# Sync-queue pacing of the y_in prefetch at the start of the final hop of each batch half

A Trainium2 kernel in raw Bass, reviewed for correctness before it was run.

## The reference

~~~python
import numpy as np
import jax
import jax.numpy as jnp
def _softmax(x, axis=-1):
    return jax.nn.softmax(x, axis=axis)
def _gelu(x):
    return jax.nn.gelu(x, approximate=True)
def _silu(x):
    return jax.nn.silu(x)
def _sigmoid(x):
    return jax.nn.sigmoid(x)
def _layernorm(x, axis=-1, eps=1e-5):
    m = jnp.mean(x, axis=axis, keepdims=True)
    v = jnp.var(x, axis=axis, keepdims=True)
    return (x - m) / jnp.sqrt(v + eps)
def _scatter_add(tgt, idx, src, axis=0):
    return tgt.at[idx].add(src)
def _segment_sum(src, seg, n):
    return jax.ops.segment_sum(src, seg, n)
kernel_name = 'mk_adj_preln_d1_adj_128_31e29c'
def setup_inputs(seed: int = 0):
    np.random.seed(seed)
    _w = jnp.asarray
    def _rec_inputs():
        import jax
        import jax.numpy as jnp
        _gk = jax.random.key(seed)
        x = -0.0002928 + 1 * jax.random.normal(jax.random.fold_in(_gk, 1), (8, 2048, 128), jnp.float32)
        _a = jax.random.bernoulli(jax.random.fold_in(_gk, 2), 0.00195312, (2048, 2048))
        _a = jnp.logical_or(_a, jnp.swapaxes(_a, -1, -2))
        _a = jnp.logical_or(_a, jnp.eye(2048, dtype=bool))
        _af = _a.astype(jnp.float32)
        _af = _af * jax.random.uniform(jax.random.fold_in(_gk, 3), (2048, 2048), jnp.float32, 0.05, 0.0846872)
        adj = _af
        return x, adj
    x, adj = _rec_inputs()
    def _L0_gnn_setup():
        import jax, jax.numpy as jnp
        import numpy as np
        from jax import lax
        CONV_ORDER = 3
        def _chebyshev(adj, x, order):
            def step(carry, _):
                nxt = jnp.einsum('ij,bjc->bic', adj, carry)
                return (nxt, nxt)
            _, xs = lax.scan(step, x, None, length=order)
            return jnp.moveaxis(xs, 0, -1)
        key = jax.random.key(seed)
        k1, k2, k3, k4 = jax.random.split(key, 4)
        B, E, C_in, C_out, K, n_adjs = (8, 4096, 128, 128, CONV_ORDER, 2)
        x_1 = jax.random.normal(k1, (B, E, C_in), dtype=jnp.float32)
        adj0 = jax.random.normal(k2, (E, E), dtype=jnp.float32) / np.sqrt(E)
        adj1 = jax.random.normal(k3, (E, E), dtype=jnp.float32) / np.sqrt(E)
        kdim = K * n_adjs + 1
        std = 1.414 * np.sqrt(2.0 / float((C_in + C_out) * kdim))
        weight_1 = std * jax.random.normal(k4, (C_in, C_out, kdim), dtype=jnp.float32)
        return {'x_1': x_1, 'adj0': adj0, 'adj1': adj1, 'weight_1': weight_1}
    _L0_gnn_all = _L0_gnn_setup()
    _L0_gnn_in = {k: v for k, v in _L0_gnn_all.items() if k in ('weight_1', )}
    del _L0_gnn_all
    return {
        "x": x,
        "adj": adj,
        "L0_gnn_weight_1": _L0_gnn_in["weight_1"],
    }
def reference(x, adj, L0_gnn_weight_1):
    import jax
    import jax.numpy as jnp
    def _L0_gnn_ref(x_1, adj0, adj1, weight_1):
        import jax, jax.numpy as jnp
        import numpy as np
        from jax import lax
        CONV_ORDER = 3
        def _chebyshev(adj, x, order):
            def step(carry, _):
                nxt = jnp.einsum('ij,bjc->bic', adj, carry)
                return (nxt, nxt)
            _, xs = lax.scan(step, x, None, length=order)
            return jnp.moveaxis(xs, 0, -1)
        parts = [x_1[..., None], _chebyshev(adj0, x_1, CONV_ORDER), _chebyshev(adj1, x_1, CONV_ORDER)]
        x_all = jnp.concatenate(parts, axis=3)
        y_1 = jnp.einsum('bnik,iok->bno', x_all, weight_1)
        return y_1
    h = jnp.maximum(_layernorm(x, axis=-1), 0.0)
    x = x + _L0_gnn_ref(h, adj, adj, L0_gnn_weight_1)
    return x
_drawn_inputs = setup_inputs
def setup_inputs(seed=0):
    import zlib
    import numpy as np
    out = dict(_drawn_inputs(seed))
    spreads = {}
    factors = {}
    for name, (base, spread) in spreads.items():
        noise = np.random.default_rng([zlib.crc32(name.encode()), seed]).standard_normal(out[name].shape)
        drawn = base * np.exp(spread * noise) if base else spread * noise
        out[name] = jnp.asarray(drawn.astype(out[name].dtype))
    for name, factor in factors.items():
        out[name] = (out[name] * factor).astype(out[name].dtype)
    return out
~~~

## The kernel before

This version failed with a data race:

~~~text
RaceCondition: Single-core race (core 0)
READ(y_in) without proper synchronization with prior op WRITE(y_in) that updates y_landed1 to 272, but this READ only waited on y_landed1 >= 256. The prior op is SDMA packets on HWDGE queue of SP (qSPDynamicHW) engines 0,1,2,3,4,5,6,7,8,9,10,11,12,13,14,15 (#121 on engine 0).
Prior Instruction I-266 :  SP DMACopy out=[dt.float32@y_in_set+512:[[1024, 128], [1, 512]], R64[SP_bcreg0_lo:SP_bcreg0_hi]] in=[dt.float32@y_spill_set:R[SP_tmp_264][[1536, 128], [1, 512]], R64[SP_bcreg0_lo:SP_bcreg0_hi]] queue=qSPDynamicHW mode=Copy oob_is_err=True cce_op=AluOpType.bypass single_packet=False ant_dge_precooked=True  update:S[y_landed1]+=16
Current Instruction I-2714 : DVE TensorTensor wait:S[u_ready]>=R[DVE_tmp_2689] out=[dt.float32@u_sum_set:[[512, 128], [1, 512]]] in=[dt.float32@ps_hop1_set:[[512, 128], [1, 512]], dt.float32@y_in_set+512:[[1024, 128], [1, 512]]] op=AluOpType.add  update:S[summed1]++1
~~~

~~~python
from contextlib import ExitStack
import concourse.bass as bass
import concourse.mybir as mybir
P = 128
B, N, C = 8, 2048, 128
NB = N // P
HB = B // 2
W = HB * C
PW = W // 2
TERMS = 4
HOPS = 3
STAGES = 2 * HOPS
PAIRS = NB // 2
CH = NB * P // 2
EPS = 1e-5
F32 = mybir.dt.float32
F32R = mybir.dt.float32r
ALU = mybir.AluOpType
ACT = mybir.ActivationFunctionType
def build(nc, x, adj, weight, out):
    ctx = ExitStack()
    with ctx:
        def sb(name, shape, dt=F32):
            return ctx.enter_context(nc.sbuf_tensor(name, shape, dt))
        def pb(name, shape):
            return ctx.enter_context(nc.psum_tensor(name, shape, F32))
        def sem(name):
            return ctx.enter_context(nc.semaphore(name))
        def sems(name):
            return [sem(f"{name}{slot}") for slot in range(2)]
        spill = nc.dram_tensor("y_spill", [2 * NB, P, 3 * W], F32, kind="Internal").ap()
        u_hi = sb("u_hi", [P, 2, NB, W], F32R)
        u_lo = sb("u_lo", [P, 2, NB, W], F32R)
        a_raw = sb("a_raw", [P, 2, CH])
        a_hi = sb("a_hi", [P, 2, NB * P], F32R)
        a_lo = sb("a_lo", [P, 2, NB * P], F32R)
        y_in = sb("y_in", [P, 2, W])
        x_res = sb("x_res", [P, 2, W])
        u_sum = sb("u_sum", [P, W])
        x_in = sb("x_in", [P, 2, W])
        x_norm = sb("x_norm", [P, 2, PW])
        ht_hi = sb("ht_hi", [P, 2, PW], F32R)
        ht_lo = sb("ht_lo", [P, 2, PW], F32R)
        y_out = sb("y_out", [P, 2, 3 * W])
        v_hi = sb("v_hi", [P, TERMS * C], F32R)
        v_lo = sb("v_lo", [P, TERMS * C], F32R)
        ident = sb("ident", [P, P])
        bn = sb("bn", [P, 2, 6])
        mean_var = sb("mean_var", [P, 2, 2, 2])
        std = sb("std", [P, 2, 2])
        rstd = sb("rstd", [P, 2])
        eps = sb("eps", [P, 1])
        w_raw = y_out[:, 0, :]
        ps_hop = [pb(f"ps_hop{s}", [P, W]) for s in range(2)]
        ps_turn = [pb(f"ps_turn{s}", [P, 512]) for s in range(2)]
        ps_proj = [pb(f"ps_proj{s}", [P, 2, TERMS * C]) for s in range(2)]
        w_landed = sem("w_landed")
        w_summed = sem("w_summed")
        v_hi_ready = sem("v_hi_ready")
        v_ready = sem("v_ready")
        ident_zero = sem("ident_zero")
        ident_ready = sem("ident_ready")
        eps_ready = sem("eps_ready")
        x_landed = sems("x_landed")
        x_used = sems("x_used")
        bn_ready = sem("bn_ready")
        stats_ready = sems("stats_ready")
        std_ready = sems("std_ready")
        rstd_ready = sem("rstd_ready")
        norm_ready = sems("norm_ready")
        turned = sems("turned")
        ht_hi_ready = sems("ht_hi_ready")
        ht_ready = sems("ht_ready")
        projected = sems("projected")
        proj_hi_ready = sems("proj_hi_ready")
        proj_ready = sems("proj_ready")
        spilled = sems("spilled")
        a_landed = sems("a_landed")
        a_hi_ready = sems("a_hi_ready")
        a_ready = sems("a_ready")
        hop_done = sems("hop_done")
        y_landed = sems("y_landed")
        res_landed = sems("res_landed")
        summed = sems("summed")
        u_hi_ready = sem("u_hi_ready")
        u_ready = sem("u_ready")
        out_ready = sems("out_ready")
        stored = sem("stored")
        def final(s):
            return s % HOPS == HOPS - 1
        def inner_before(s):
            return NB * (s - s // HOPS)
        def ds(start, size):
            return bass.ds(start, size)
        def rows(tensor, copy, ib):
            return tensor[:, copy, ds(ib, 1), :].rearrange("p a w -> p (a w)")
        def pair_rows(tensor, copy, ib, w):
            return tensor[:, copy, ds(ib, 1), w * PW:(w + 1) * PW].rearrange("p a (b c) -> p (a b) c", b=2)
        def pair_terms(v, w):
            return y_out[:, v, :].rearrange("p (k q b c) -> p k q b c", k=3, q=2, b=2)[:, :, w]
        block = ctx.enter_context(nc.Block())
        @block.sync
        def _(sp):
            def load_x(unit, v, turn):
                if not (isinstance(turn, int) and turn == 0):
                    sp.wait_ge(x_used[v], 2 * turn)
                sp.dma_start(x_in[:, v, :], x[ds(unit, 1), :, :].rearrange("a p w -> (a p) w")
                             ).then_inc(x_landed[v], 16)
            def load_a(ib, u, turn):
                for c in range(2):
                    if turn is not None:
                        sp.wait_ge(a_ready[u], 2 * turn + c + 1)
                    sp.dma_start(a_raw[:, c, :],
                                 adj[ds(ib, 1), :, c * CH:(c + 1) * CH].rearrange("a p w -> (a p) w")
                                 ).then_inc(a_landed[c], 16)
            def load_y(s, ib, u):
                k = HOPS - 1 - s % HOPS
                unit = NB * (s // HOPS) + ib
                sp.dma_start(y_in[:, u, :],
                             spill[ds(unit, 1), :, k * W:(k + 1) * W].rearrange("a p w -> (a p) w")
                             ).then_inc(y_landed[u], 16)
                if final(s):
                    sp.dma_start(x_res[:, u, :], x[ds(unit, 1), :, :].rearrange("a p w -> (a p) w")
                                 ).then_inc(res_landed[u], 16)
            sp.dma_start(w_raw[:, 0:7 * C], weight).then_inc(w_landed, 16)
            load_x(0, 0, 0)
            load_x(1, 1, 0)
            load_a(0, 0, None)
            with sp.Fori(0, PAIRS) as i:
                for v in range(2):
                    load_x(2 * i + 2 + v, v, i + 1)
            for s in range(STAGES):
                n0 = PAIRS * s
                proj = s == HOPS - 1
                if s % HOPS == 0:
                    for v in range(2):
                        sp.wait_ge(spilled[v], 16 * PAIRS * (s // HOPS + 1))
                if s == 0:
                    load_y(s, 0, 0)
                def turn(i, last):
                    n = n0 + i
                    for u in range(2):
                        if u == 0:
                            nxt = (s, 2 * i + 1)
                        elif not last:
                            nxt = (s, 2 * i + 2)
                        elif s < STAGES - 1:
                            nxt = (s + 1, 0)
                        else:
                            break
                        load_a(nxt[1], u, n)
                        if nxt[0] % HOPS == 0 and nxt[0] != s:
                            for v in range(2):
                                sp.wait_ge(spilled[v], 16 * PAIRS * (nxt[0] // HOPS + 1))
                        if final(s) and s == nxt[0]:
                            sp.wait_ge(out_ready[1 - u], PAIRS * (s // HOPS) + i + u)
                        elif not (u == 0 and isinstance(n, int) and n == 0):
                            sp.wait_ge(summed[1 - u], n + u)
                        load_y(*nxt, 1 - u)
                        if proj and not last:
                            load_x(NB + 2 * i + 2 + u, u, PAIRS + i + 1)
                with sp.Fori(0, PAIRS - 1) as i:
                    turn(i, False)
                turn(PAIRS - 1, True)
        @block.gpsimd
        def _(pool):
            nc.gpsimd.memset(ident[:], 0.0).then_inc(ident_zero, 1)
            nc.gpsimd.memset(eps[:], EPS).then_inc(eps_ready, 1)
            pool.wait_ge(ident_zero, 1)
            nc.gpsimd.affine_select(out=ident[:], in_=ident[:], compare_op=ALU.not_equal, fill=1.0,
                                    base=0, pattern=[[-1, P]], channel_multiplier=1
                                    ).then_inc(ident_ready, 1)
            def store_y(unit, v):
                for w in range(2):
                    pool.wait_ge(proj_hi_ready[w], unit + 1)
                pool.dma_start(spill[ds(unit, 1), :, :].rearrange("a p w -> (a p) w"),
                               y_out[:, v, :]).then_inc(spilled[v], 16)
            def store_out(unit, u, m):
                pool.wait_ge(out_ready[u], m + 1)
                pool.dma_start(out[ds(unit, 1), :, :].rearrange("a p w -> (a p) w"),
                               u_sum[:]).then_inc(stored, 16)
            with pool.Fori(0, PAIRS) as i:
                for v in range(2):
                    store_y(2 * i + v, v)
            with pool.Fori(0, PAIRS) as i:
                for v in range(2):
                    store_out(2 * i + v, v, i)
                    store_y(NB + 2 * i + v, v)
            with pool.Fori(0, PAIRS) as i:
                for v in range(2):
                    store_out(NB + 2 * i + v, v, PAIRS + i)
            pool.wait_ge(stored, 16 * 2 * NB)
        @block.tensor
        def _(pe):
            def turn_pair(w, unit):
                pe.wait_ge(norm_ready[w], unit + 1)
                pe.wait_ge(ht_ready[w], unit)
                for b in range(2):
                    last = nc.tensor.transpose(ps_turn[w][:, b * P:(b + 1) * P],
                                               x_norm[:, w, b * C:(b + 1) * C], ident[:])
                last.then_inc(turned[w], 1)
            def project(w, unit):
                pe.wait_ge(ht_ready[w], unit + 1)
                pe.wait_ge(proj_ready[w], unit)
                for b in range(2):
                    cols = slice(b * P, (b + 1) * P)
                    for n, (h, v) in enumerate(((ht_hi, v_lo), (ht_hi, v_hi), (ht_lo, v_hi))):
                        last = nc.tensor.matmul(ps_proj[w][:, b, :], h[:, w, cols], v[:],
                                                start=n == 0, stop=n == 2)
                last.then_inc(projected[w], 1)
            def hop(s, u, n):
                r = s % 2
                pe.wait_ge(summed[u], n)
                for jb in range(NB):
                    if jb in (0, NB // 2):
                        pe.wait_ge(a_ready[u], 2 * n + 1 + jb // (NB // 2))
                    if jb in (0, NB - 2, NB - 1):
                        rows = NB - 2 if jb == 0 else jb + 1
                        if s % HOPS:
                            pe.wait_ge(u_ready, inner_before(s) - NB + rows)
                        elif jb == 0:
                            for w in range(2):
                                pe.wait_ge(proj_ready[w], NB * (s // HOPS + 1))
                    cols = slice(jb * P, (jb + 1) * P)
                    nc.tensor.matmul(ps_hop[u][:], a_hi[:, u, cols], u_lo[:, r, jb, :],
                                     start=jb == 0, stop=False)
                    nc.tensor.matmul(ps_hop[u][:], a_hi[:, u, cols], u_hi[:, r, jb, :],
                                     start=False, stop=False)
                    last = nc.tensor.matmul(ps_hop[u][:], a_lo[:, u, cols], u_hi[:, r, jb, :],
                                            start=False, stop=jb == NB - 1)
                last.then_inc(hop_done[u], 1)
            pe.wait_ge(ident_ready, 1)
            turn_pair(0, 0)
            pe.wait_ge(v_ready, 1)
            with pe.Fori(0, NB) as unit:
                turn_pair(1, unit)
                project(0, unit)
                turn_pair(0, unit + 1)
                project(1, unit)
            for s in range(STAGES):
                if s != HOPS - 1:
                    with pe.Fori(0, PAIRS) as i:
                        for u in range(2):
                            hop(s, u, PAIRS * s + i)
                    continue
                def turn(i, last):
                    for u in range(2):
                        unit = NB + 2 * i + u
                        turn_pair(1, unit)
                        hop(s, u, PAIRS * s + i)
                        project(0, unit)
                        if not (last and u == 1):
                            turn_pair(0, unit + 1)
                        project(1, unit)
                with pe.Fori(0, PAIRS - 1) as i:
                    turn(i, False)
                turn(PAIRS - 1, True)
        @block.scalar
        def _(act):
            def relu_turned(w, unit):
                act.wait_ge(turned[w], unit + 1)
                act.wait_ge(projected[w], unit)
                nc.scalar.activation(ht_hi[:, w, :], ps_turn[w][:, 0:PW], ACT.Relu
                                     ).then_inc(ht_hi_ready[w], 1)
            def std_dev(w, unit):
                act.wait_ge(stats_ready[w], unit + 1)
                nc.scalar.activation(std[:, w, :], mean_var[:, w, :, 1], ACT.Sqrt, bias=eps[:]
                                     ).then_inc(std_ready[w], 1)
            def proj_hi(write, ib, w, unit, v, turn):
                act.wait_ge(projected[w], unit + 1)
                nc.scalar.activation(pair_rows(u_hi, write, ib, w), ps_proj[w][:, :, 3 * C:4 * C], ACT.Copy)
                act.wait_ge(spilled[v], 16 * turn)
                nc.scalar.activation(pair_terms(v, w), ps_proj[w][:, :, 0:3 * C].rearrange(
                    "p b (k c) -> p k b c", k=3), ACT.Copy).then_inc(proj_hi_ready[w], 1)
            def split_hi(u, n):
                act.wait_ge(hop_done[u], n)
                for c in range(2):
                    blocks = 2 * n + u + 1
                    act.wait_ge(a_landed[c], 16 * blocks)
                    nc.scalar.activation(a_hi[:, u, c * CH:(c + 1) * CH], a_raw[:, c, :], ACT.Copy
                                         ).then_inc(a_hi_ready[u], 1)
            def hop_hi(s, u, n, ib):
                act.wait_ge(summed[u], n + 1)
                nc.scalar.activation(rows(u_hi, (s + 1) % 2, ib), u_sum[:], ACT.Copy
                                     ).then_inc(u_hi_ready, 1)
            act.wait_ge(eps_ready, 1)
            std_dev(0, 0)
            act.wait_ge(w_summed, 1)
            nc.scalar.activation(v_hi[:], w_raw[:, 0:TERMS * C], ACT.Copy).then_inc(v_hi_ready, 1)
            std_dev(1, 0)
            relu_turned(0, 0)
            def project_turn(i):
                for v in range(2):
                    unit = 2 * i + v
                    relu_turned(1, unit)
                    std_dev(0, unit + 1)
                    proj_hi(0, unit, 0, unit, v, i)
                    relu_turned(0, unit + 1)
                    std_dev(1, unit + 1)
                    proj_hi(0, unit, 1, unit, v, i)
            with act.Fori(0, PAIRS // 2) as i:
                project_turn(i)
            split_hi(0, 0)
            with act.Fori(PAIRS // 2, PAIRS) as i:
                project_turn(i)
            for s in range(STAGES):
                proj = s == HOPS - 1
                def turn(i, last):
                    n = PAIRS * s + i
                    for u in range(2):
                        ib = 2 * i + u
                        unit = NB + ib
                        end = last and u == 1
                        if proj:
                            relu_turned(1, unit)
                            if not end:
                                std_dev(0, unit + 1)
                        if not (s == STAGES - 1 and end):
                            split_hi(1 - u, n + u)
                        if not final(s):
                            hop_hi(s, u, n, ib)
                        if proj:
                            proj_hi((s + 1) % 2, ib, 0, unit, u, PAIRS + i)
                            if not end:
                                relu_turned(0, unit + 1)
                                std_dev(1, unit + 1)
                            proj_hi((s + 1) % 2, ib, 1, unit, u, PAIRS + i)
                if final(s):
                    with act.Fori(0, PAIRS - 1) as i:
                        turn(i, False)
                    turn(PAIRS - 1, True)
                else:
                    with act.Fori(0, PAIRS) as i:
                        turn(i, False)
        @block.vector
        def _(dve):
            def stats(w, unit, v, turn, between=None):
                dve.wait_ge(x_landed[v], 16 * (turn + 1))
                dve.wait_ge(stats_ready[1 - w], unit + w)
                dve.wait_ge(norm_ready[w], unit)
                for b in range(2):
                    last = nc.vector.bn_stats(bn[:, b, :], x_in[:, v, w * PW + b * C:w * PW + (b + 1) * C])
                last.then_inc(bn_ready, 1)
                dve.wait_ge(bn_ready, 2 * unit + w + 1)
                if between:
                    turned_lo(*between)
                for b in range(2):
                    last = nc.vector.bn_aggr(mean_var[:, w, b, :], bn[:, b, :])
                last.then_inc(stats_ready[w], 1)
            def normalise(w, unit, v):
                dve.wait_ge(std_ready[w], unit + 1)
                dve.wait_ge(norm_ready[1 - w], unit + w)
                nc.vector.reciprocal(rstd[:], std[:, w, :]).then_inc(rstd_ready, 1)
                dve.wait_ge(turned[w], unit)
                dve.wait_ge(rstd_ready, 2 * unit + w + 1)
                for b in range(2):
                    last = nc.vector.tensor_scalar(x_norm[:, w, b * C:(b + 1) * C],
                                                   x_in[:, v, w * PW + b * C:w * PW + (b + 1) * C],
                                                   mean_var[:, w, b, 0:1], rstd[:, b:b + 1],
                                                   ALU.subtract, ALU.mult)
                last.then_inc(norm_ready[w], 1)
                dve.wait_ge(norm_ready[w], unit + 1)
                dve.sem_inc(x_used[v], 1)
            def turned_lo(w, unit):
                dve.wait_ge(ht_hi_ready[w], unit + 1)
                nc.vector.scalar_tensor_tensor(out=ht_lo[:, w, :], in0=ps_turn[w][:, 0:PW], scalar=0.0,
                                               in1=ht_hi[:, w, :].bitcast(F32), op0=ALU.max,
                                               op1=ALU.subtract).then_inc(ht_ready[w], 1)
            def proj_lo(write, ib, w, unit):
                dve.wait_ge(proj_hi_ready[w], unit + 1)
                nc.vector.tensor_tensor(pair_rows(u_lo, write, ib, w), ps_proj[w][:, :, 3 * C:4 * C],
                                        pair_rows(u_hi, write, ib, w).bitcast(F32), ALU.subtract
                                        ).then_inc(proj_ready[w], 1)
            def split_lo(u, n):
                for c in range(2):
                    cols = slice(c * CH, (c + 1) * CH)
                    dve.wait_ge(a_hi_ready[u], 2 * n + c + 1)
                    nc.vector.tensor_tensor(a_lo[:, u, cols], a_raw[:, c, :],
                                            a_hi[:, u, cols].bitcast(F32), ALU.subtract
                                            ).then_inc(a_ready[u], 1)
            def hop_sum(s, u, n, ib):
                dve.wait_ge(hop_done[u], n + 1)
                dve.wait_ge(y_landed[u], 16 * (n + 1))
                if final(s):
                    dve.wait_ge(stored, 16 * (NB * (s // HOPS) + ib))
                else:
                    dve.wait_ge(u_ready, inner_before(s) + ib)
                nc.vector.tensor_tensor(u_sum[:], ps_hop[u][:], y_in[:, u, :], ALU.add
                                        ).then_inc(summed[u], 1)
                if final(s):
                    m = n - PAIRS * s + PAIRS * (s // HOPS)
                    dve.wait_ge(res_landed[u], 16 * (m + 1))
                    dve.wait_ge(summed[u], n + 1)
                    nc.vector.tensor_tensor(u_sum[:], u_sum[:], x_res[:, u, :], ALU.add
                                            ).then_inc(out_ready[u], 1)
                else:
                    dve.wait_ge(u_hi_ready, inner_before(s) + ib + 1)
                    nc.vector.tensor_tensor(rows(u_lo, (s + 1) % 2, ib), u_sum[:],
                                            rows(u_hi, (s + 1) % 2, ib).bitcast(F32), ALU.subtract
                                            ).then_inc(u_ready, 1)
            stats(0, 0, 0, 0)
            dve.wait_ge(w_landed, 16)
            nc.vector.tensor_tensor(w_raw[:, C:4 * C], w_raw[:, C:4 * C], w_raw[:, 4 * C:7 * C], ALU.add
                                    ).then_inc(w_summed, 1)
            normalise(0, 0, 0)
            dve.wait_ge(v_hi_ready, 1)
            nc.vector.tensor_tensor(v_lo[:], w_raw[:, 0:4 * C], v_hi[:].bitcast(F32), ALU.subtract
                                    ).then_inc(v_ready, 1)
            stats(1, 0, 0, 0)
            normalise(1, 0, 0)
            turned_lo(0, 0)
            def project_turn(i):
                for v in range(2):
                    unit = 2 * i + v
                    stats(0, unit + 1, 1 - v, i + v, between=(1, unit))
                    normalise(0, unit + 1, 1 - v)
                    proj_lo(0, unit, 0, unit)
                    stats(1, unit + 1, 1 - v, i + v, between=(0, unit + 1))
                    normalise(1, unit + 1, 1 - v)
                    proj_lo(0, unit, 1, unit)
            with dve.Fori(0, PAIRS // 2) as i:
                project_turn(i)
            split_lo(0, 0)
            with dve.Fori(PAIRS // 2, PAIRS) as i:
                project_turn(i)
            for s in range(STAGES):
                proj = s == HOPS - 1
                if final(s):
                    dve.wait_ge(u_ready, inner_before(s))
                if s == HOPS:
                    dve.wait_ge(stored, 16 * NB)
                def turn(i, last):
                    n = PAIRS * s + i
                    for u in range(2):
                        ib = 2 * i + u
                        unit = NB + ib
                        end = last and u == 1
                        if proj:
                            if end:
                                turned_lo(1, unit)
                            else:
                                stats(0, unit + 1, 1 - u, PAIRS + i + u, between=(1, unit))
                                normalise(0, unit + 1, 1 - u)
                        if not (s == STAGES - 1 and end):
                            split_lo(1 - u, n + u)
                        hop_sum(s, u, n, ib)
                        if proj:
                            proj_lo((s + 1) % 2, ib, 0, unit)
                            if not end:
                                stats(1, unit + 1, 1 - u, PAIRS + i + u, between=(0, unit + 1))
                                normalise(1, unit + 1, 1 - u)
                            proj_lo((s + 1) % 2, ib, 1, unit)
                if final(s):
                    with dve.Fori(0, PAIRS - 1) as i:
                        turn(i, False)
                    turn(PAIRS - 1, True)
                else:
                    with dve.Fori(0, PAIRS) as i:
                        turn(i, False)
def kernel(x, adj, L0_gnn_weight_1):
    import numpy as np
    import concourse.bacc as bacc
    from concourse.bass_utils import run_bass_kernel_spmd
    x_units = np.ascontiguousarray(
        x.reshape(2, HB, NB, P, C).transpose(0, 2, 3, 1, 4)).reshape(2 * NB, P, W)
    panels = np.ascontiguousarray(
        adj.reshape(NB, P, NB, P).transpose(0, 3, 2, 1)).reshape(NB, P, NB * P)
    weight = np.ascontiguousarray(L0_gnn_weight_1.transpose(0, 2, 1)).reshape(C, 7 * C)
    nc = bacc.Bacc("TRN2", target_bir_lowering=False, num_devices=1)
    arrays = {"x_units": x_units, "panels": panels, "weight": weight}
    args = [nc.dram_tensor(name, a.shape, F32, kind="ExternalInput").ap() for name, a in arrays.items()]
    out = nc.dram_tensor("out", (2 * NB, P, W), F32, kind="ExternalOutput").ap()
    build(nc, *args, out)
    got = run_bass_kernel_spmd(nc, [arrays], core_ids=[0]).results[0]["out"]
    return got.reshape(2, NB, P, HB, C).transpose(0, 3, 1, 2, 4).reshape(B, N, C)
~~~

## The change

The kernel projects the normalised input through four combined weight terms, then applies the adjacency matrix three times in Horner form for each half of the batch. The sync queue prefetches each spilled term block into a two-slot `y_in` buffer and, for the last hop, the residual input into `x_res`. The change makes the sync queue wait, on entering a final stage, until the previous stage's last odd block has been summed. Slot 1 of `y_in` is then free before the first odd block of the final stage is loaded into it.

~~~diff
--- before.py
+++ after.py
@@ -136,8 +136,10 @@
                     for v in range(2):
                         sp.wait_ge(spilled[v], 16 * PAIRS * (s // HOPS + 1))
                 if s == 0:
                     load_y(s, 0, 0)
+                if final(s):
+                    sp.wait_ge(summed[1], n0)
                 def turn(i, last):
                     n = n0 + i
                     for u in range(2):
                         if u == 0:
~~~

## The check

The check is the build for the chip, then a run in the instruction-level simulator with its race detector on. The run must end, and the outputs must be finite and agree with the reference within bounds. The ways it can end:

A. it passes
B. a data race: two accesses to the same memory (SBUF, PSUM or DRAM) that nothing orders, a PSUM bank conflict among them
C. a semaphore race: a wait that different increments can meet, or an increment or clear that is not ordered with a wait and can change what the wait sees
D. deadlock or hang: instructions wait on each other for ever, whether the build finds the cycle, the simulator stops, or the run times out
E. NaN or inf turns up in an output or on the way
F. wrong values: finite, but they differ from the reference by more than the check allows
G. a read of memory that was never written or still holds another tile's data, or an access out of bounds
H. the build refuses the kernel: no space, an operand or instruction that the hardware rules do not allow, or a check of the builder such as low-precision accumulation
I. the chip stops the program with an error

## The review, before the run

**The reported race.** The reader waited for `y_landed1 >= 256 = 16*(n+1)`, so n=15: the last odd block of stage 1. The write that takes `y_landed1` to 272 is the 17th load of slot 1, which is stage 2, i=0, u=0, `nxt=(2,1)`. Its guard is `sp.wait_ge(out_ready[1 - u], PAIRS * (s // HOPS) + i + u)`, here `out_ready[1] >= 0`, which holds nothing back.

The added `sp.wait_ge(summed[1], n0)` has n0=16. `summed[1]` rises once per odd `hop_sum`, so 16 means that the n=15 read has completed. At s=5 the old guard is `out_ready[1] >= 8`, already met in stage 2. The new wait is `summed[1] >= 40`, the last odd sum of stage 4.

**Other `y_in` and `x_res` refills**
- Slot 0 entering a final stage is loaded in the previous stage's last turn behind `summed[0] >= 16` (40 for s=5). Safe.
- Inside a final stage, u=0 waits `out_ready[1] >= base+i` and u=1 waits `out_ready[0] >= base+i+1`. Each is the previous user of that slot, and `out_ready` follows both the `y_in` and `x_res` reads. Safe.
- Leaving stage 2, slot 0 waits `summed[0] >= 24`, then slot 1 waits `summed[1] >= 24`. Safe.
- `x_res[0]` for stage 5 is reloaded in stage 4. DVE passed `dve.wait_ge(stored, 16 * NB)` at s=3, so its stage 2 readers are long done.

**Could the new wait deadlock?** This place deserves the least trust. `summed[1]=16` needs four things:
- `hop(1,1,15)`, whose panel was loaded at stage 1, i=7, u=0.
- y block 15, issued in that same turn.
- `split_lo(0,16)`, which precedes that `hop_sum` on DVE and needs the 33rd panel. `load_a(0,1,15)` issues it in stage 1's last turn, before the new wait.
- `u_ready >= 31`, from DVE's own earlier work.

Nothing SP issues after the wait is needed. Units 16 and 17 of x were loaded in the first phase. Stage 5 has the same shape without projection.

**Stage 2 beyond the old failure point**
- x slots: `load_x(NB+2i+2+u, u, PAIRS+i+1)` waits `x_used[u] >= 2*(9+i)`, the two uses of unit 16+2i+u. i=0..6 loads units 18..31. DVE's `x_landed` counts, 16*(9+i) and 16*(10+i), match.
- `y_out`: `spilled[v] >= 16*(8+i)` covers the previous store of that slot.
- `u_hi`/`u_lo` copy 1 is overwritten while hops read copy 0. ACT's `split_hi` waited for `hop_done` 16 on both slots, so stage 1's readers are finished.
- Pool alternates `store_out` and `store_y`. Each `store_out` needs only the current sum, and each `store_y` needs PE work that follows the hop. No cycle appears.
- Last turn: unit 31 skips statistics and `turn_pair(0, 32)` on all three engines alike.

**Stages 3–5**
- Stage 3 hops wait `proj_ready[w] >= 32`. The second-half spills are waited for at 256 per slot, after the panel that stage 2 still needs has been issued.
- `inner_before` gives 0, 16, 32, 32, 48, 64, consistent with every `u_ready` and `u_hi_ready` wait.
- `u_sum`: inner stages wait on `u_ready`, final stages on `stored`. The boundaries are covered by `u_ready >= inner_before(s)` and `stored >= 256`. Only one output store is in flight at a time.
- The last Pool wait, 16*32=512, equals all stores.

**PSUM.** Two hop, two transpose and four projection banks make eight. PE rewrites a bank only after `summed`, `ht_ready` or `proj_ready`, each of which follows the last ACT and DVE read.

**Layout and numerics.** Panels are transposed as the stationary operand requires. The term order k=2,1,0 gives Horner, and the weights of the two equal adjacencies are summed. The three-product hi/lo split retains good precision. Every column of `y_out` is written before it is stored. SBUF use is about 205 KiB of roughly 208.

Chances: A 88%, B 4%, C 1%, D 2%, E 1%, F 2%, G 0.5%, H 1%, I 0.5%.

Forecast: A

## The result

The version passed the check.

## Why

**The reported race is closed by the added line.** The racing read waited for `y_landed1 >= 256`, which is `16 * (n + 1)` at n = 15. It is therefore the sum of the last odd block of stage 1. Slot 1 is loaded eight times in stage 0 and eight times in stage 1, so 272 belongs to load 17. That load is issued at stage 2, i = 0, u = 0.

In the version before, two things stood in front of that load. `sp.wait_ge(out_ready[1 - u], PAIRS * (s // HOPS) + i + u)` asked for zero. `load_a` waited for `a_ready[0]` up to 34, the second half of `split_lo(0, 16)`. On DVE that split comes directly before the `hop_sum` that reads slot 1, so the ordering stopped one instruction short.

`sp.wait_ge(summed[1], n0)` now asks for 16. The sixteenth increment of `summed[1]` is attached to the racing add itself.

**Stage 5 has the same shape.** `out_ready[1] >= 8` is already met by stage 2, and the added wait asks for 40, the last odd sum of stage 4. The earlier run's message names this one race and nothing from stage 5, so whether stage 5 would also have raced is not shown.

**Later trips were already covered.** Once i is at least 1, `out_ready[1] >= base + i` names a final add of the same stage, which follows the read of `y_in`. For slot 0, the previous stage's last turn waits for `summed[0] >= 16`, or 40 before stage 5. `x_res[1]` has no earlier reader at stage 2, and at stage 5 `out_ready[1] >= 8` covers it.

**The wait does not close a cycle.**
- In DVE order, `split_lo(0, 16)` comes before `hop_sum(1, 1, 15)` and needs panel 33.
- In SP order, `load_a(nxt[1], u, n)` at stage 1, i = 7, u = 1 fetches panel 33 before the new wait.
- Block 15 of y was issued at u = 0 of that turn.

**Slips that would have broken it (all not run).**
- Waiting on `summed[0]` would add nothing, because the preceding slot-0 load already required 16 there.
- Asking for `n0 + 1` would hang. The seventeenth odd sum needs a panel and a y block that SP issues only after the wait.
- Placing the wait before stage 1's last `load_a` would hang. SP would hold panel 33, ACT and DVE would wait for it in the split, and the awaited sum stands behind that split.

**The rest of the kernel.** The two versions differ only in these two lines. The earlier run's message shows nothing past the race at the start of stage 2. The pass is therefore the first result shown for what follows: the interleaved second projection, the `stored` waits on `u_sum`, and stages 3 to 5. `inner_before` gives 0, 16, 32, 32, 48, 64, which agrees with the `u_ready` waits. `ps_hop`, `ps_turn` and `ps_proj` are rewritten only after `summed`, `ht_ready` and `proj_ready`.

**What the evidence does not settle.** The pass does not show how far the outputs lie inside the bound. It does not show what the wait costs in time, and SP now holds back the next panel load as well. It does not show whether a wait placed only before the y load would pass.

## On a chip

The pass leaves open whether the hi/lo split and the `Sqrt` keep their accuracy on silicon: how ScalarE rounds into `F32R` is shown nowhere, and the Trainium skill's page "ScalarE: Activation LUTs" gives `sqrt` a loose budget of 65536 ULP, beside a measured maximum of 58 ULP over [1,2). `proj_lo` also reads `u_hi` from an `ACT.Copy` that carries no increment of its own and relies on the next copy's increment; by the code this rests on in-order completion in ScalarE, and no chip run is shown.

## The review in hindsight

The forecast was right. The deciding step was turning 256 and 272 into a trip: n = 15 for the reader, load 17 of slot 1 for the writer, and then finding that its guard asked for `out_ready[1] >= 0`. With that, the added wait could be checked as a number, 16, against the increment of the very instruction that raced.

The second useful step was asking what SP still owed when it blocks. Finding panel 33 and y block 15 ahead of the wait, with the earlier panel and the `u_ready` count, ruled out the hang.

There is one real gap. The review says that `proj_ready` "follows the last ACT and DVE read" without noting that `proj_hi` issues two copies and puts `then_inc(proj_hi_ready[w], 1)` only on the second. The claim holds if ScalarE finishes its copies in order, and the detector raised no objection, but no line of the code was quoted to close it.

It also did not mention that the old `load_a` waits already reached the split just before the reader, which shows how small the missing piece of ordering was.

## What to carry to other kernels

When a loop switches which semaphore guards a buffer refill, work out the guard at the first trip after the switch: a counter that belongs to the new phase may ask for zero, or for a value met long ago, and so say nothing about the old phase's last reader. Take both counts from the race report and turn them into loop trips before judging a fix. For an added wait on a DMA-issuing engine, list what that engine still has to issue before the awaited increment can happen, and check that all of it stands earlier in its program.
